# A change to a kernel

A Trainium2 kernel in raw Bass. Each change is traced through the code before it is run; then its result is given, and at the end why.

## The inputs

From the reference program:

~~~python
kernel_name = 'mk_adaln_ffn_d2_seqx_r4_7b47c7'
~~~

The reference program's inputs, by name, type and shape:

~~~text
x: float32 [16, 256, 256]
fside_16xSxS_0: float32 [16, 256, 256]
cond_64: float32 [16, 64]
mask_BxS_bk0: bool [16, 256]
L0_cond_g_in: float32 [256]
L0_cond_null_attn_bias: float32 [16]
L0_cond_Wq: float32 [256, 1024]
L0_cond_Wkv: float32 [256, 128]
L0_cond_Wo: float32 [1024, 256]
L0_cond_g_out: float32 [256]
L0_ffn_router_w: float32 [8, 256]
L0_ffn_W1: float32 [8, 256, 1024]
L0_ffn_b1: float32 [8, 1024]
L0_ffn_W2: float32 [8, 1024, 256]
L0_ffn_b2: float32 [8, 256]
L1_cond_wt: float32 [8, 256]
L1_cond_wg: float32 [8, 64]
L1_cond_w_gate: float32 [8, 256, 128]
L1_cond_w_up: float32 [8, 256, 128]
L1_cond_w_down: float32 [8, 128, 256]
L1_cond_sw_gate: float32 [256, 256]
L1_cond_sw_up: float32 [256, 256]
L1_cond_sw_down: float32 [256, 256]
L1_ffn_gate_w: float32 [8, 256]
L1_ffn_gate_b: float32 [8]
L1_ffn_expert_w: float32 [8, 256, 256]
L1_ffn_expert_b: float32 [8, 256]
~~~

## The kernel

This version passes the check below. Parts that the changes do not touch are left out, as marked.

~~~python
import numpy as np
def kernel_body(
    nc, x, side, cond_t, null_kv, mask, g_in, null_bias, wq, wkv, wo, router_t,
    w1, b1, w2, b2, wt_t, wg_t, moe_gate, moe_up, moe_down, sw_gate, sw_up, sw_down,
    gate_w_t, gate_b, expert_w_t, expert_b, g_out, out,
):
    from contextlib import ExitStack
    import concourse.bass as bass
    from concourse import mybir
    F32 = mybir.dt.float32
    BF16 = mybir.dt.bfloat16
    F16 = mybir.dt.float16
    I32 = mybir.dt.int32
# ... lines 14 to 16 left out
    AXX = mybir.AxisListType.X
    P = 128
    B, S, D = 16, 256, 256
    KD = D // P
    NB = S // P
    T = B * S
    NC = T // P
    H, DH = 16, 64
    INNER = H * DH
    NPAIR = H // 2
    W0, W1C = 1 + P, 1 + S
    SW = W0 + W1C
    EPS = 1e-5
    BIG = float(2.0 ** 100)
    QL = S // 4
    KEY0 = S - QL
    LW = QL + 1
    NTW = B // 2
    E0, FF = 8, 1024
    NF = FF // P
# ... lines 37 to 45 left out
    E2 = 8
    RT = 3
# ... lines 48 to 51 left out
    with ctx:
        def sb(name, shape, dt=F32):
            return ctx.enter_context(nc.sbuf_tensor(name, shape, dt))
        def sem(name):
            return ctx.enter_context(nc.semaphore(name))
        psum = ctx.enter_context(nc.psum_tensor("psum", [P, 8, 512], F32))
        bank = [psum[:, k, :] for k in range(8)]
        tokens = sb("tokens", [P, NC, D])
        big_w = sb("big_w", [P, E0 * KD * FF])
        arena = sb("arena", [P, 23216])
# ... lines 62 to 64 left out
            def take(self, *shape, rows=P):
                n = int(np.prod(shape))
                ap = self.base[0:rows, self.at:self.at + n]
                self.at += n
                assert self.at <= self.base.shape[1], self.at
                if len(shape) == 2:
                    ap = ap.rearrange("p (a b) -> p a b", b=shape[1])
                if len(shape) == 3:
                    ap = ap.rearrange("p (a b c) -> p a b c", b=shape[1], c=shape[2])
                return ap
        ident = sb("ident", [P, P])
        ones = sb("ones", [P, P])
        before = sb("before", [P, P])
# ... lines 78 to 81 left out
        ones_bf = sb("ones_bf", [P, P], BF16)
# ... lines 83 to 87 left out
        nb_bc = sb("nb_bc", [P, H])
# ... lines 89 to 96 left out
        A = Arena(arena)
# ... lines 98 to 106 left out
        L = Arena(arena)
        L.at = A.at
        bias = A.take(H, SW)
# ... lines 110 to 117 left out
        NSIM, NPR, NPN, NPT = 4, 2, 4, 4
# ... lines 119 to 128 left out
        bias_l = L.take(NPAIR, LW)
# ... lines 130 to 134 left out
        q_l = L.take(NPAIR, P)
        k_l = L.take(2, LW)
# ... lines 137 to 139 left out
        pt_l = [L.take(NPAIR * P) for _ in range(2)]
# ... lines 141 to 273 left out
        Y.at = max(G.at, E0 * NF * D + Z.at)
# ... lines 275 to 296 left out
        X = Arena(big_w)
        X.at = V.at
        y_null = units[:, :, :].rearrange("p a b -> p (a b)")[:, 0:2 * D].bitcast(F32).rearrange("p (a d) -> p a d", a=2)
        ew_s = X.take(KD, E2, D)
        EBW = E2 * D // P
        eb_rows = X.take(E2 * D // 2).bitcast(BF16)
# ... lines 303 to 306 left out
        gb_bc = X.take(E2)
        NU = NC // 2
        N = Arena(arena)
        p_s = N.take(NC, D)
# ... lines 311 to 316 left out
        N.at = NC * D
# ... lines 318 to 320 left out
        c_mid = [N.take(M1) for _ in range(RT)]
        c_midt = [N.take(M1) for _ in range(RT)]
        c_y = [N.take(D) for _ in range(RT)]
        N.at = NC * D
        yk = [N.take(2 * NB, D) for _ in range(RT)]
        z_s = [N.take(NB, D) for _ in range(RT)]
        z_t = [N.take(KD, S) for _ in range(RT)]
# ... lines 328 to 344 stand in the diff
        gnm = Q.take(NC)
        gex = Q.take(NC, E1)
# ... lines 347 to 368 left out
        leak = [Q.take(S) for _ in range(NSH)]
        gu = [Q.take(2 * S) for _ in range(NSH)]
        mid = [[Q.take(S) for _ in range(NSH)] for _ in range(2)]
        token2_i = sb("token2_i", [P, NC], I32)
# ... lines 373 to 385 stand in the diff
        ld_w = sem("ld_w")
        ld_bias = sem("ld_bias")
# ... lines 388 to 392 left out
        ld_v = sem("ld_v")
        const = sem("const")
        gconst = sem("gconst")
        early = sem("early")
# ... lines 397 to 405 stand in the diff
        xnorm = sem("xnorm")
        x_ps = sem("x_ps")
# ... lines 408 to 433 left out
        h_st = [sem(f"h_st{k}") for k in range(4)]
# ... lines 435 to 456 left out
        y_st = [sem(f"y_st{k}") for k in range(2)]
# ... lines 458 to 481 left out
        c_yc = sem("c_yc")
        d_z1 = sem("d_z1")
# ... lines 484 to 490 stand in the diff
        d_exp = sem("d_exp")
        d_ok = sem("d_ok")
        d_e = sem("d_e")
        d_ge = sem("d_ge")
        d_r1 = sem("d_r1")
        d_res = sem("d_res")
        d_all = sem("d_all")
# ... lines 498 to 503 left out
        d_got = [sem(f"d_got{k}") for k in range(3)]
        d_st = [sem(f"d_st{k}") for k in range(3)]
# ... lines 506 to 515 stand in the diff
            eng.sem_inc(held)
        NSETUP = 8
# ... lines 518 to 525 left out
        def more_gates(eng):
            eng.wait_ge(d_all, 1)
            return eng.value_load(many_i[0:1, 0:1], min_val=0, max_val=1) == 1
        eb_in = sem("eb_in")
        eb_ok = sem("eb_ok")
        eb_set = sem("eb_set")
        NEB = 3
# ... lines 533 to 539 stand in the diff
        def unit(v):
            c = 4 * v if v < NU // 2 else 4 * (v - NU // 2) + 1
            return slice(c, c + NB + 1, NB), (c, c + NB)
        NULL_UNITS = {11: (0, 1), 12: (2, 3), 13: (4, 5), 14: (6, 7)}
# ... lines 544 to 551 stand in the diff
                eng.tensor_tensor(leak[q], gu[q][:, 0:S], leak[q], ALU.subtract).then_inc(a_lkd, 1)
                hold(eng, a_lkd, 2 * b + q + 1)
# ... lines 554 to 564 stand in the diff
                    sp.dma_start(x2[:, cs, :], xr[:, cs, :]).then_inc(ld_x2[u], 16)
            def load_shared():
# ... lines 567 to 571 left out
                ):
                    sp.dma_start(dst, src).then_inc(ld_v, 16)
            sp.dma_start(mask_u8, mask).then_inc(ld_mask, 16)
            for t in range(2):
                sp.dma_start(x_l[t * QL:(t + 1) * QL, :, :], late_x[t, KEY0:S, :, :]).then_inc(ld_x[0], 16)
            for dst, src in (
                (gin[:, :], g_in), (wkv_r, wkv.rearrange("(k p) n -> p k n", p=P)),
                (wq_s, wq.rearrange("(k p) n -> p k n", p=P)), (nb_bc[:, :], null_bias.partition_broadcast(P)),
                (nk_col[0:DH, :], null_kv[0:1, :].rearrange("a d -> d a")),
                (nk_col[DH:P, :], null_kv[0:1, :].rearrange("a d -> d a")),
                (nv_col[0:DH, :], null_kv[1:2, :].rearrange("a d -> d a")),
                (nv_col[DH:P, :], null_kv[1:2, :].rearrange("a d -> d a")),
                (gout[:, :], g_out), (router[:, :, :], router_t.rearrange("(k p) e -> p k e", p=P)),
            ):
# ... lines 586 to 591 stand in the diff
                    sp.dma_start(tokens[:, k * n:(k + 1) * n, :], xr[:, k * n:(k + 1) * n, :]).then_inc(ld_x[k], 16)
                sp.dma_start(null_v[0:1, :], null_kv[1:2, :]).then_inc(ld_bias, 16)
                sp.dma_start(bias[:, :, 1:W0], side[:, 0:P, 0:P].rearrange("h q k -> q h k")).then_inc(ld_bias, 16)
                sp.dma_start(bias[:, :, W0 + 1:SW], side[:, P:S, :].rearrange("h q k -> q h k")).then_inc(ld_bias, 16)
# ... lines 596 to 599 left out
                with sp.Fori(0, NC // 4) as r:
                    for u in range(4):
                        sp.wait_ge(hnorm, 4 * r + u + 1)
                        sp.dma_start(h_dram[bass.ds((4 * r + u) * P, P), :], h_n[u]).then_inc(h_st[u], 16)
                load_x()
# ... lines 605 to 611 stand in the diff
                sp.dma_start(wo_s, wo.rearrange("(j p) n -> p j n", p=P)).then_inc(ld_wo, 16)
                sp.dma_start(big_w[:, :], w1).then_inc(ld_w1, 16)
                sp.wait_ge(hnorm, NTW + 1)
                sp.dma_start(h_late[0:1, :], h_l[0:1, NTW, :]).then_inc(l_hs, 16)
                sp.dma_start(h_late[1:, :].rearrange("(c p) d -> p c d", p=P), h_l[:, 0:NTW, :]).then_inc(l_hs, 16)
                sp.wait_ge(l_ht, (NTW + 2) // 2)
                sp.wait_ge(l_hs, 32)
# ... lines 619 to 627 left out
            outr = out.rearrange("(c p) d -> p c d", p=P)
# ... lines 629 to 631 left out
            def store_tiles(tiles, rows, late):
                def store_tile(i, u):
                    sp.wait_ge(dn_ev, i + 1 + 2)
                    sp.dma_start(rows[bass.ds(i * P, P), :], y_s[u]).then_inc(y_st[u], 16)
# ... lines 636 to 662 left out
            sp.wait_ge(ld_v, 16 * NLD2)
# ... lines 664 to 666 left out
            ):
                sp.dma_start(dst, src).then_inc(eb_in if dst is eb_f else ld_v, 16)
            sp.wait_ge(eb_ok, 7)
            for n in range(NEB):
                sp.dma_start(eb_rows[n:n + 1, :].rearrange("a (p k) -> a p k", k=EBW), eb_part[n]).then_inc(eb_set, 16)
            with sp.Fori(0, TILES2 // RT) as r:
# ... lines 673 to 690 stand in the diff
        @block.gpsimd
        def _(pool):
            pool.memset(ident[:, :], 0.0).then_inc(const, 1)
            pool.memset(ones[:, :], 1.0).then_inc(const, 1)
            pool.memset(ones_bf[:, :], 1.0).then_inc(const, 1)
# ... lines 696 to 719 left out
            with pool.If(general):
                pool.sem_inc(normed, NPR)
# ... lines 722 to 729 left out
                pool.wait_ge(ld_bias, 48)
                for c0 in (1, W0 + 1 + P):
                    pool.affine_select(out=bias[:, :, c0:c0 + P], in_=bias[:, :, c0:c0 + P], compare_op=ALU.is_ge, fill=-BIG,
                                       base=0, pattern=[[0, H], [-1, P]], channel_multiplier=1).then_inc(gconst, 1)
                pool.wait_ge(gsetup, NGSETUP)
                pool.sem_inc(gconst, 1)
                with pool.Fori(0, B) as b:
# ... lines 737 to 743 stand in the diff
                        pool.wait_ge(gconst, 1)
                    rows = bias_l[t * QL:(t + 1) * QL, :, 0:QL]
                    pool.affine_select(out=rows, in_=rows, compare_op=ALU.is_ge, fill=-BIG, base=0,
                                       pattern=[[0, NPAIR], [-1, QL]], channel_multiplier=1).then_inc(gconst, 1)
# ... lines 748 to 750 left out
                for t in range(2):
                    pool.iota(seq_i[t * QL:(t + 1) * QL, :], [[2 * KEY0, NTW]], base=(t + 1) * KEY0, channel_multiplier=0).then_inc(slots, 1)
                pool.wait_ge(slots, 3)
                pool.iota(row_i[:, :], [[KEY0, B]], base=-CAPACITY, channel_multiplier=1).then_inc(slots, 1)
                pool.wait_ge(gsetup, 5)
                for t in range(2):
                    pool.tensor_copy(bias_p[t][:, :, QL], bias_l[:, :, QL]).then_inc(slots, 1)
                pool.wait_ge(slots, 6)
                def masked_bias(c, first):
                    for t in range(2):
                        if not first:
                            hold(pool, l_sub, 2 * c - 1 + t)
                        pool.tensor_tensor(bias_p[t][:, :, 0:QL], bias_l[:, :, 0:QL],
                                           pen_l[:, bass.ds(2 * c + t, 1), :].broadcast_to([P, NPAIR, QL]), ALU.add).then_inc(l_bp, 1)
# ... lines 765 to 767 left out
            def gather_rows(dst, rows, idx, done):
                pool.indirect_dma_start(dst, None, rows, bass.IndirectOffsetOnAxis(ap=idx, axis=0)).then_inc(done, 16)
# ... lines 770 to 824 left out
        def _(pe):
            pe.sem_inc(g_ps, 2)
            b_s, b_t, b_pv, b_a, b_b = bank[0:2], bank[2:4], bank[4:6], bank[6], bank[7]
            def project_x(b, first):
# ... lines 829 to 841 left out
                for j in range(4):
                    bk = (b_a, b_b)[j % 2]
# ... lines 844 to 866 left out
            def qk(b, s):
                g, bk = b * H + s, b_s[s % 2]
                half = slice(DH * (s % 2), DH * (s % 2) + DH)
# ... lines 870 to 879 left out
            def turn(b, s):
                g, bk = b * H + s, b_t[s % 2]
# ... lines 882 to 934 left out
            def project_late_kv(c):
                pe.wait_ge(x_ev, c + 1)
                for k in range(KD):
                    pe.matmul(bank[7][:, 2 * P:3 * P], wk_s[:, k, :], xt_l[:, k, :], start=k == 0, stop=k == KD - 1)
                for t in range(2):
                    for k in range(KD):
                        mm = pe.matmul(bank[7][0:QL, 3 * P + t * DH:3 * P + (t + 1) * DH], xt_l[:, k, t * QL:(t + 1) * QL],
                                       wv_s[:, k, :], start=k == 0, stop=k == KD - 1)
                mm.then_inc(k_ps, 1)
            def project_late_q(c):
                for j in range(NPAIR):
                    for k in range(KD):
                        mm = pe.matmul(bank[j // 4][:, (j % 4) * P:(j % 4 + 1) * P], wq_s[:, k, j * P:(j + 1) * P], xt_l[:, k, :],
                                       start=k == 0, stop=k == KD - 1)
# ... lines 949 to 961 stand in the diff
                    mm = pe.transpose(bank[4 + j // 4][0:LW, (j % 4) * P:(j % 4 + 1) * P], ex_l[t][:, j, :], ident[:, :])
                mm.then_inc(l_t, 1)
# ... lines 964 to 970 stand in the diff
                    mm = pe.matmul(bk[:, 0:D], lhs(j), wo_s[:, j, :], start=j == 0, stop=j == NPAIR - 1)
                mm.then_inc(o_ps, 1)
            def attend_late(c, first, last):
# ... lines 974 to 981 left out
                if not last:
                    pe.wait_ge(v_ev, c + 1)
                    turn_late_x(c + 1)
                pe.wait_ge(l_sub, 2 * c + 1)
# ... lines 986 to 995 stand in the diff
                if not last:
                    if not first:
# ... lines 998 to 1048 left out
            def numbers(cells, n):
                assert E0 == E1 == E2
                return nc.values_load_multi_w_load_instructions(
                    cells, engines=[mybir.EngineType.PE], min_val=0, max_val=E0 - 1,
                    skip_runtime_bounds_check_because="a place among 8, or how many of 7 comparisons hold")[1]
# ... lines 1054 to 1203 left out
            def shared_down(b, u):
                pe.wait_ge(a_md, 2 * b + 2)
                if not isinstance(b, int) or b > 0:
                    pe.wait_ge(a_dc, b)
                for n in range(NB):
                    for q in range(NSH):
                        mm = pe.matmul(bank[6][:, n * D:(n + 1) * D], mid[u][q][:, n * P:(n + 1) * P], md_s[:, E1 + q, :],
                                       start=q == 0, stop=q == NSH - 1)
                mm.then_inc(a_d, 1)
            def shared(b, alone=False):
                for q in range(NSH):
                    shared_up(b, q, b == 0)
                if not alone:
                    shared_down(b - 1, (b - 1) % 2)
# ... lines 1218 to 1285 left out
            def choice_step(i, u, turn_no, e_down, e_up):
                static = isinstance(i, int)
# ... lines 1288 to 1308 left out
            def turn_z(b, u):
                pe.wait_ge(d_z, b + 1)
                if not isinstance(b, int) or b > 0:
                    pe.wait_ge(d_ztc, 2 * b)
                for k in range(KD):
                    for n in range(NB):
                        mm = pe.transpose(bank[0][:, k * S + n * P:k * S + (n + 1) * P], z_s[u][:, n, k * P:(k + 1) * P], ident[:, :])
                mm.then_inc(d_zt, 1)
# ... lines 1317 to 1370 stand in the diff
                    for n in range(NB):
                        o = bank[2 + e % 2][:, n * D:(n + 1) * D]
                        for k in range(KD):
                            pe.matmul(o, z_t[0][:, k, n * P:(n + 1) * P], ew_s[:, k, e, :], start=k == 0, stop=False)
                        mm = pe.matmul(o, ones_bf[:, :], eb_rows[:, e * D:(e + 1) * D], start=False, stop=True)
                    mm.then_inc(d_e, 1)
# ... lines 1377 to 1381 left out
        def _(act):
            act.sem_inc(t_eva, 1)
            b_a, b_b = bank[6], bank[7]
            def copies(b):
                act.wait_ge(x_ps, b + 1)
                act.copy(xn_t[:, :, 1:1 + S], b_a.rearrange("p (k t) -> p k t", k=KD)).then_inc(x_ev, 1)
                act.wait_ge(k_ps, b + 1)
                act.copy(k_t[:, 1:1 + S], b_b[:, 0:S]).then_inc(k_ev, 1)
                for j in range(4):
                    act.wait_ge(q_ps, 4 * b + j + 1)
                    act.copy(q_t[:, 2 * j:2 * j + 2, :], (b_a, b_b)[j % 2].rearrange("p (a t) -> p a t", a=2)).then_inc(q_ev, 1)
            def attend(b, more):
                for s in range(H):
# ... lines 1395 to 1397 left out
                    for n, (c0, c1) in enumerate(((0, W0), (W0, SW))):
                        a = act.activation(pr[:, s % NPR, c0:c1], sim[:, s % NSIM, c0:c1], ACT.Exp,
                                           bias=nmax[:, s % NSIM, n:n + 1], scale=-1.0,
# ... lines 1401 to 1490 left out
            def relu_half(j):
                e = act.value_load(tile_e[0:1, bass.ds(j, 1)], min_val=0, max_val=E0 - 1)
                hold(act, t_ps, j + 1)
                for f in range(NF // 2):
                    a = act.activation(act_t[:, f, :], bank[3][:, f * P:(f + 1) * P], ACT.Relu,
                                       bias=b1_s[:, bass.ds(e * NF + f, 1)])
# ... lines 1497 to 1514 left out
            def copy_shared(b):
                act.wait_ge(a_d, b + 1)
                act.copy(p_s[:, unit(b)[0], :], bank[6].rearrange("p (n d) -> p n d", n=NB)).then_inc(a_dc, 1)
# ... lines 1518 to 1525 left out
            def shared(b, alone=False):
                for q in range(NSH):
                    copy_up(b, q)
                if not alone:
                    copy_shared(b - 1)
# ... lines 1531 to 1543 left out
            act.copy(iota_rep, iota_f[:, :].unsqueeze(2).broadcast_to([P, P, NTC])).then_inc(rep_ok, 1)
            act.wait_ge(lsub, 2)
            act.activation(gex, gex, ACT.Exp, scale=0.5).then_inc(lexp, 1)
# ... lines 1547 to 1549 left out
            def choice_step(i, u, turn_no):
                static = isinstance(i, int)
                if not static or i < TILES2:
                    act.wait_ge(c_g, i + 1)
                    act.copy(c_gt[u], bank[0][:, 0:D].rearrange("p (k t) -> p k t", k=KD)).then_inc(c_gc, 1)
                if not static or 4 <= i:
# ... lines 1556 to 1559 left out
                    act.copy(c_y[w], bank[5][:, 0:D]).then_inc(c_yc, 1)
                if not static or 1 <= i < TILES2 + 1:
                    v = (u - 1) % RT
                    act.wait_ge(c_up, i)
                    act.copy(c_leak[v], bank[2 + v][:, 0:M1]).then_inc(c_lk, 1)
            for i in range(3 * RT):
                choice_step(i, i % RT, i // RT)
            with act.Fori(3, TILES2 // RT) as r:
                for u in range(RT):
# ... lines 1569 to 1624 stand in the diff
        @block.vector
        def _(dve):
            dve.sem_inc(dn_ev, 2)
            dve.sem_inc(t_evd, 1)
# ... lines 1629 to 1631 left out
            dve.tensor_reduce(early_f[:, :], mv[:, :, 0:KEY0], mybir.AxisListType.XY, ALU.max).then_inc(early, 1)
            dve.wait_ge(early, 1)
            dve.tensor_copy(early_i[:, :], early_f[:, :]).then_inc(early, 1)
            def scale_weights():
# ... lines 1636 to 1639 left out
                for k in range(KD):
                    dve.tensor_scalar(wq_s[:, k, :], wq_s[:, k, :], gin[:, k:k + 1], DH ** -0.5, ALU.mult, ALU.mult).then_inc(setup, 1)
# ... lines 1642 to 1644 left out
                    dve.tensor_scalar(wv_s[:, k, :], wkv_r[:, k, DH:], gin[:, k:k + 1], None, ALU.mult).then_inc(setup, 1)
# ... lines 1646 to 1728 left out
            def attend_late(c, first, last):
                at = [0]
# ... lines 1731 to 1765 left out
            def late_attention():
# ... lines 1767 to 1771 left out
                for c in range(NTW):
                    st = dve.bn_aggr(mv_l[:, c, :], st_l[:, c, :])
# ... lines 1774 to 1780 stand in the diff
                dve.tensor_scalar(pen_l, pen_u8.rearrange("p (b k) -> p b k", b=B), BIG, -BIG, ALU.mult, ALU.add).then_inc(gsetup, 1)
                dve.wait_ge(xsd, 1)
                dve.reciprocal(rstd_l[:, 0:NTW], rstd_l[:, 0:NTW]).then_inc(gch0, 1)
# ... lines 1784 to 1787 left out
                dve.wait_ge(gsetup, 5)
# ... lines 1789 to 1802 left out
                dve.reciprocal(rstd_l, rstd_l).then_inc(gch0, 1)
                dve.wait_ge(gch0, end + 2)
                for c in range(NTW + 1):
                    dve.tensor_scalar(h_l[:, c, :], o_l[:, c, :], mv_l[:, c, 0:1], rstd_l[:, c:c + 1], ALU.subtract, ALU.mult).then_inc(hnorm, 1)
            steps = [0]
            def link(ins):
                steps[0] += 1
                ins.then_inc(dch, 1)
# ... lines 1811 to 1815 left out
            def general_routing():
# ... lines 1817 to 1834 left out
                def search():
                    half = NC // 2
                    b5 = [P, half, NCAND, E0]
                    larger = cmp_s[:, 0:NCAND * E0 * NC].rearrange("p (c k e) -> p c k e", c=NC, k=NCAND)
                    def step(r):
                        at = [0]
                        def chain(ins):
# ... lines 1842 to 1932 left out
            def late_routing():
                b9, b8 = [P, NTW + 1, E0], [P, NTW, E0]
                rows = psum[:, 0:2, :].rearrange("p a f -> p (a f)")
# ... lines 1936 to 2256 left out
            def choice_step(i, u):
                static = isinstance(i, int)
# ... lines 2259 to 2274 left out
            def sum_choices(b, u, turn_no):
# ... lines 2276 to 2280 left out
                for k in range(2):
                    if k:
                        hold(dve, d_z1, b + 1)
                    for n in range(NB):
                        base = z_s[u][:, n, :] if k else p_s[:, bass.ds(b * NB + n, 1), :].rearrange("p a d -> p (a d)")
                        m = dve.scalar_tensor_tensor(z_s[u][:, n, :], yk[u][:, 2 * n + k, :], w_k[:, k, bass.ds(b * NB + n, 1)], base,
                                                     ALU.mult, ALU.add)
                        if n == NB - 1:
# ... lines 2289 to 2341 stand in the diff
                                             ).then_inc(d_res if c else d_r1, 1)
                    yield
# ... lines 2344 to 2365 stand in the diff
                for u in range(RT):
# ... lines 2367 to 2374 stand in the diff
                    if e == 0 and not first:
                        hold(dve, d_st[0], 16 * b + 16 * len(range(0, B, RT)))
                    if e:
                        hold(dve, f_r, E2 * b + e)
                    for n in range(NB):
                        base = res[0][:, n, :] if e else x2[:, bass.ds(b * NB + n, 1), :].rearrange("p a d -> p (a d)")
                        m = dve.scalar_tensor_tensor(res[0][:, n, :], ge[e % 2][:, n, :], gate[:, bass.ds(b, 1), e], base, ALU.mult, ALU.add)
                    m.then_inc(f_r, 1)
                hold(dve, f_r, E2 * b + E2)
                dve.sem_inc(d_res, 1)
# ... lines 2385 to 2390 stand in the diff
def kernel(**inputs):
# ... lines 2392 to 2430 left out
~~~

## The check

Each version is built for the chip and then run in the instruction-level simulator with its race detector on. The run must end, and the outputs must be finite and agree with the reference within bounds. A version can fail by a data race, a semaphore race, a deadlock, NaN or inf, wrong values, a read of memory that it has not written, or a refusal by the build. The simulator fills memory that was never written with NaN and refuses most reads of bytes that still belong to an earlier tile. The race detector takes semaphore waits and drains, with what follows from them, as order. Queue order serves between TensorE's matmuls and transposes, except in the row-tile case below; on another engine it does not order a compute instruction's write after an earlier compute instruction's read, whatever the distance. It also counts as data races, when nothing orders them, two engines on one PSUM bank and 32-partition quadrant, reads included; two matmuls from different row tiles of one tiling mode into one bank and quadrant; and two Pool instructions in which different Q7 cores both read or both write the same 16 partitions, the cores being counted from each operand's start partition. A wait on an engine's compute instruction covers its earlier compute instructions. Most reads of SBUF or PSUM bytes last written under another tensor's name are refused, padding included.

## Change 1, to the kernel above

~~~diff
--- before.py
+++ after.py
@@ -328,17 +328,20 @@
         ge = [N.take(NB, D) for _ in range(2)]
         res = [N.take(NB, D) for _ in range(RT)]
         pooled = N.take(KD)
-        flog = N.take(E2)
-        ftop = N.take(8)
-        fnm = N.take(1)
-        fkeep = N.take(E2)
-        fex = N.take(E2)
-        fsum = N.take(1)
-        fgate = N.take(E2)
+        flog = [N.take(E2) for _ in range(RT)]
+        ftop = [N.take(8) for _ in range(RT)]
+        fdiff = [N.take(1) for _ in range(RT)]
+        gsort = [N.take(2) for _ in range(RT)]
+        gb_half = N.take(E2)
+        flogs = N.take(B, E2)
         gate = N.take(B, E2)
-        gsort = [N.take(8) for _ in range(RT)]
-        fcnt = N.take(1)
-        feq = N.take(1)
+        flower = N.take(B, E2)
+        feq1 = N.take(B, E2)
+        feq2 = N.take(B, E2)
+        fmax1 = N.take(B)
+        fmax2 = N.take(B)
+        fcnt1 = N.take(B)
+        fcnt2 = N.take(B)
         fmany = N.take(1)
         Q = Arena(arena[:, E0 * NF * D:])
         glog = Q.take(NC, E1)
@@ -373,13 +376,13 @@
         pos_k_i = sb("pos_k_i", [P, NC, 2], I32)
         hi_k_i = Q.take(2 * NC).bitcast(I32).rearrange("p (c k) -> p c k", k=2)
         tile_e2, row_tok2 = tile_e, row_tok
-        d_top = sb("d_top", [P, 8], mybir.dt.uint32)
-        d_ids = [sb(f"d_ids{k}", [P, 8], I32) for k in range(RT)]
+        d_top = [sb(f"d_top{k}", [P, 8], mybir.dt.uint32) for k in range(RT)]
         many_i = sb("many_i", [P, 1], I32)
         h_dram = nc.dram_tensor("h_sorted_from", [T, D], F32, kind="Internal").ap()
         h_late = nc.dram_tensor("h_late", [1 + B * QL, D], F32, kind="Internal").ap()
         y_late = nc.dram_tensor("y_late", [TILES_L * P, D], F32, kind="Internal").ap()
         x1_dram = nc.dram_tensor("x1", [T, D], F32, kind="Internal").ap()
+        z_kept = nc.dram_tensor("z_kept", [B, P, KD * S], F32, kind="Internal").ap()
         y2_dram = nc.dram_tensor("y2_sorted", [TILES2 * P, D], F32, kind="Internal").ap()
         y_dram = nc.dram_tensor("y_sorted", [TILES * P, D], F32, kind="Internal").ap()
         ld_x = [sem(f"ld_x{k}") for k in range(4)]
@@ -397,9 +400,6 @@
         gsetup = sem("gsetup")
         gch0 = sem("gch0")
         slots = sem("slots")
-        l_hs = sem("l_hs")
-        l_bp = sem("l_bp")
-        l_pen = sem("l_pen")
         setup = sem("setup")
         xvar = sem("xvar")
         xsd = sem("xsd")
@@ -484,7 +484,10 @@
         d_z = sem("d_z")
         d_zt = sem("d_zt")
         d_ztc = sem("d_ztc")
-        d_keep = sem("d_keep")
+        d_keep = [sem(f"d_keep{k}") for k in range(RT)]
+        d_back = sem("d_back")
+        d_log = sem("d_log")
+        d_gt = sem("d_gt")
         d_lg = sem("d_lg")
         d_ch = sem("d_ch")
         d_sub = sem("d_sub")
@@ -506,10 +509,9 @@
         held = sem("held")
         rep_ok = sem("rep_ok")
         ld_vg = sem("ld_vg")
-        null_got = sem("null_got")
-        nch = sem("nch")
         l_sub, l_e, l_p, l_t, l_tc, l_pv = simmed, exped, normed, turned, pt_ev, pv
         l_ac, l_oc, l_ht, l_htc, l_lg, late_qk = at_ev, o_ev, h_ps, h_ev, lg_ps, scores
+        l_hs, l_bp, l_pen, null_got = h_st
         lt_ps, lt_ev, l_in, l_out, l_rows, l_beat, l_won, l_rep = cpart, csum, tie_in, tie_ps, recip, at_done, last_ps, v_ps
         def hold(eng, s, value):
             eng.wait_ge(s, value)
@@ -533,7 +535,6 @@
         NLD2 = 6
         NLDG = 5
         NLD3 = 3
-        NCH = 10
         block = ctx.enter_context(nc.Block())
         SH_X, SH_T, SH_G = 4, 10, 12
         SH_L = 6
@@ -544,8 +545,6 @@
         UNIT_CHUNKS = [c for v in range(NU) for c in unit(v)[1]]
         def up_bank(b):
             return 4 if isinstance(b, int) and b >= SH_G else 1
-        def late_shared(s):
-            return range(SH_G, SH_G + 2) if s == 0 else range(SH_G + 1 + s, min(SH_G + 2 + s, B))
         def shared_products(eng, b, u):
             for q in range(NSH):
                 hold(eng, a_lk, 3 * (2 * b + q + 1))
@@ -554,11 +553,11 @@
                 eng.tensor_tensor(mid[u][q], leak[q], gu[q][:, S:], ALU.mult).then_inc(a_md, 1)
         @block.sync
         def _(sp):
-            for s in h_st + y_st:
+            for s in y_st:
                 sp.sem_inc(s, 16)
             xr = x.rearrange("(c p) d -> p c d", p=P)
             late_x = x.rearrange("(c t s) d -> t s c d", t=2, s=S)
-            late_side = side.rearrange("(j t) q k -> t q j k", t=2)
+            late_side = side.rearrange("(m t u) q k -> t u q m k", t=2, u=2)
             def load_x():
                 for u in range(4):
                     cs = slice(u * NC // 4, (u + 1) * NC // 4)
@@ -586,6 +585,8 @@
                 sp.dma_start(dst, src).then_inc(ld_w, 16)
             general = branch(sp)
             with sp.If(general):
+                for s in h_st:
+                    sp.sem_inc(s, 16)
                 sp.wait_ge(ld_x[0], 32)
                 for k in range(4):
                     n = NC // 4
@@ -605,7 +606,8 @@
             with sp.Else():
                 for t in range(2):
                     rows = slice(t * QL, (t + 1) * QL)
-                    sp.dma_start(bias_l[rows, :, 0:QL], late_side[t, KEY0:S, :, KEY0:S]).then_inc(ld_bias, 16)
+                    for u in range(2):
+                        sp.dma_start(bias_l[rows, u * NPAIR // 2:(u + 1) * NPAIR // 2, 0:QL], late_side[t, u, KEY0:S, :, KEY0:S]).then_inc(ld_bias, 16)
                     sp.dma_start(v_l[QL:LW, t, :], null_kv[1:2, :]).then_inc(ld_bias, 16)
                 sp.dma_start(pen_u8.rearrange("p (b k) -> p b k", b=B),
                              mask.rearrange("a (b s) -> (a b) s", s=S)[:, KEY0:S].partition_broadcast(P)).then_inc(l_pen, 16)
@@ -673,18 +675,20 @@
                 for u in range(RT):
                     sp.wait_ge(c_yc, RT * r + u + 1)
                     sp.dma_start(y2_dram[bass.ds((RT * r + u) * P, P), :], c_y[u]).then_inc(c_st[u], 16)
-            def store_sequence(b, u):
-                sp.wait_ge(d_res, b + 1)
-                sp.dma_start(outr[:, bass.ds(b * NB, NB), :], res[u]).then_inc(d_st[u], 16)
-            with sp.Fori(0, B // RT) as r:
-                for u in range(RT):
-                    store_sequence(RT * r + u, u)
-            for b in range(B - B % RT, B):
-                store_sequence(b, b % RT)
+            for b in range(B + 2):
+                if b < B:
+                    sp.wait_ge(d_ztc, 2 * b + 2)
+                    sp.dma_start(z_kept[b], z_t[b % RT].rearrange("p k t -> p (k t)")).then_inc(d_keep[b % RT], 16)
+                if b >= 2:
+                    sp.wait_ge(d_res, b - 1)
+                    sp.dma_start(outr[:, (b - 2) * NB:(b - 1) * NB, :], res[(b - 2) % RT]).then_inc(d_st[(b - 2) % RT], 16)
             for u in range(RT):
                 sp.wait_ge(d_st[u], 16 * len(range(u, B, RT)))
+                sp.wait_ge(d_keep[u], 16 * len(range(u, B, RT)))
             with sp.If(more_gates(sp)):
                 with sp.Fori(0, B) as b:
+                    hold(sp, d_e, 2 * B + E2 * b)
+                    sp.dma_start(z_t[0].rearrange("p k t -> p (k t)"), z_kept[bass.ds(b, 1)].rearrange("a p d -> p (a d)")).then_inc(d_back, 16)
                     sp.wait_ge(d_res, B + b + 1)
                     sp.dma_start(outr[:, bass.ds(b * NB, NB), :], res[0]).then_inc(d_st[0], 16)
                 sp.wait_ge(d_st[0], 16 * (len(range(0, B, RT)) + B))
@@ -737,7 +741,7 @@
                     for s in range(H):
                         norm_head(b, s)
             with pool.Else():
-                pool.wait_ge(ld_bias, 64)
+                pool.wait_ge(ld_bias, 96)
                 pool.wait_ge(const, NCONST)
                 for t in range(2):
                     if t:
@@ -949,13 +953,11 @@
                     if j % 4 == 3:
                         mm.then_inc(q_ps, 1)
             def late_scores(c, t):
-                for a in range(2):
-                    bk = bank[2 * t + a]
-                    for j in range(4):
-                        for u in range(2):
-                            half = slice(u * DH, (u + 1) * DH)
-                            mm = pe.matmul(bk[half, j * LW:(j + 1) * LW], q_l[half, 4 * a + j, t * QL:(t + 1) * QL],
-                                           k_l[half, t, :], start=True, stop=True)
+                for j in range(NPAIR):
+                    for u in range(2):
+                        half, m, to = slice(u * DH, (u + 1) * DH), j // 2, slice(j % 2 * QL, (j % 2 + 1) * QL)
+                        mm = pe.matmul(bank[2 * t + u][to, m * LW:(m + 1) * LW], q_l[half, j, t * QL:(t + 1) * QL],
+                                       k_l[half, t, :], start=True, stop=True)
                 mm.then_inc(late_qk, 1)
             def turn_late(t):
                 for j in range(NPAIR):
@@ -964,7 +966,7 @@
             def weigh_late(t):
                 for u in range(2):
                     mm = pe.matmul(bank[6][u * DH:(u + 1) * DH, :].rearrange("p (j q) -> p j q", q=QL), v_l[0:LW, t, :],
-                                   pt_l[t][0:LW, :].rearrange("p (j u q) -> p j u q", u=2, q=QL)[:, :, u, :], start=True, stop=True)
+                                   pt_l[t][0:LW, u * NPAIR * QL:(u + 1) * NPAIR * QL].rearrange("p (j q) -> p j q", q=QL), start=True, stop=True)
                 mm.then_inc(l_pv, 1)
             def project_late_o(bk, lhs):
                 for j in range(NPAIR):
@@ -986,10 +988,10 @@
                 if not first:
                     pe.wait_ge(l_ac, 2 * c)
                     project_late_o(bank[0], lambda j: at_l[:, j, :])
+                if not last:
+                    project_late_kv(c + 1)
                 pe.wait_ge(l_p, 2 * c + 1)
                 turn_late(0)
-                if not last:
-                    project_late_kv(c + 1)
                 pe.wait_ge(l_tc, 2 * c + 1)
                 pe.wait_ge(v_ev, c + 1)
                 weigh_late(0)
@@ -1317,54 +1319,57 @@
             def gate_logits(b):
                 pe.wait_ge(d_ztc, 2 * b + 2)
                 if not isinstance(b, int) or b > 0:
-                    pe.wait_ge(d_ok, b)
+                    pe.wait_ge(d_log, b)
                 for k in range(KD):
                     mm = pe.matmul(bank[1][:, 0:E2], pooled[:, k:k + 1].broadcast_to([P, P]), gw_s[:, k, :],
                                    start=k == 0, stop=k == KD - 1)
                 mm.then_inc(d_lg, 1)
+            def gated_bias(b, choice, e):
+                if not isinstance(b, int) or b > 0:
+                    pe.wait_ge(d_ge, 2 * b - 1 + choice)
+                pe.matmul(bank[2 + choice].rearrange("p (n d) -> p n d", n=NB), ones_bf[:, :],
+                          eb_rows[:, bass.ds(e * D, D)].unsqueeze(1).broadcast_to([P, NB, D]), start=True, stop=False)
             def gated(b, u, choice, n, e):
-                if n == 0 and (not isinstance(b, int) or b > 0):
-                    pe.wait_ge(d_ge, 2 * b - 1 + choice)
                 o = bank[2 + choice][:, n * D:(n + 1) * D]
                 for k in range(KD):
-                    pe.matmul(o, z_t[u][:, k, n * P:(n + 1) * P], ew_s[:, k, bass.ds(e, 1), :].rearrange("p a d -> p (a d)"),
-                              start=k == 0, stop=False)
-                mm = pe.matmul(o, ones_bf[:, :], eb_rows[:, bass.ds(e * D, D)], start=False, stop=True)
+                    mm = pe.matmul(o, z_t[u][:, k, n * P:(n + 1) * P], ew_s[:, k, bass.ds(e, 1), :].rearrange("p a d -> p (a d)"),
+                                   start=False, stop=n == NB - 1 and k == KD - 1)
                 if n == NB - 1:
                     mm.then_inc(d_e, 1)
             def experts_of(b, u):
                 hold(pe, d_ok, b + 1)
-                return numbers(d_ids[u][0:1, 0:2], 2)
+                return numbers(d_top[u][0:1, 0:2].bitcast(I32), 2)
             def gated_step(b, u):
                 static = isinstance(b, int)
                 front, back, v = not static or b < B, not static or b >= 2, (u - 2) % RT
                 if back:
                     ids = experts_of(b - 2, v)
+                    gated_bias(b - 2, 0, ids[0])
                     gated(b - 2, v, 0, 0, ids[0])
                 if front:
                     turn_z(b, u)
                 if back:
                     gated(b - 2, v, 0, 1, ids[0])
+                    gated_bias(b - 2, 1, ids[1])
+                    for n in range(NB):
+                        gated(b - 2, v, 1, n, ids[1])
                 if front:
                     gate_logits(b)
-                if back:
-                    for n in range(NB):
-                        gated(b - 2, v, 1, n, ids[1])
             pe.wait_ge(c_yc, TILES2)
             pe.wait_ge(ld_v, 16 * (NLD2 + NLD3))
             pe.wait_ge(eb_set, 16 * NEB)
+            for s in range(SH_G, NU):
+                shared(s, alone=s == SH_G)
+            shared_down(NU - 1, (NU - 1) % 2)
             for b in range(RT):
-                for s in late_shared(b):
-                    shared(s, alone=s == SH_G)
                 gated_step(b, b)
-            shared_down(B - 1, (B - 1) % 2)
             with pe.Fori(1, B // RT) as r:
                 for u in range(RT):
                     gated_step(RT * r + u, u)
             for b in range(B - B % RT, B + 2):
                 gated_step(b, b % RT)
             def every_expert(b, first):
-                pe.wait_ge(d_keep, B + b + 1)
+                pe.wait_ge(d_back, 16 * b + 16)
                 for e in range(E2):
                     if not first or e >= 2:
                         pe.wait_ge(d_ge, 2 * B + E2 * b + e - 1)
@@ -1569,56 +1574,50 @@
                     choice_step(RT * r + u, u, r)
             for i in range(TILES2, TILES2 + 4):
                 choice_step(i, i % RT, i // RT)
-            def copy_z(b, u):
+            def copy_z(b, u, turn_no):
+                if not isinstance(b, int) or b >= RT:
+                    hold(act, d_keep[u], 16 * turn_no)
                 act.wait_ge(d_zt, b + 1)
                 for k in range(KD):
                     act.activation(z_t[u][:, k, :], bank[0][:, k * S:(k + 1) * S], ACT.Copy,
                                    accum_out=pooled[:, k:k + 1]).then_inc(d_ztc, 1)
-            def gates(b):
+            def gates(b, u):
                 act.wait_ge(d_sub, b + 1)
-                act.activation(fex, flog, ACT.Exp, bias=fnm[:, 0:1]).then_inc(d_exp, 1)
+                act.activation(fdiff[u], ftop[u][:, 1:2], ACT.Tanh, bias=ftop[u][:, 0:1], scale=-1.0)
+                act.copy(flogs[:, bass.ds(b, 1), :].rearrange("p a e -> p (a e)"), flog[u]).then_inc(d_exp, 1)
             def gelu(b, c):
                 act.wait_ge(d_e, 2 * b + c + 1)
                 if not isinstance(b, int) or b > 0:
                     act.wait_ge(d_r1 if c == 0 else d_res, b)
                 act.activation(ge[c].rearrange("p n d -> p (n d)"), bank[2 + c], ACT.Gelu).then_inc(d_ge, 1)
-            def keep_z(b, u):
-                act.wait_ge(d_ztc, 2 * b + 2)
-                act.copy(p_s[:, bass.ds(b * NB, NB), :], z_t[u]).then_inc(d_keep, 1)
-            def gated_step(b, u):
+            def gated_step(b, u, turn_no):
                 static = isinstance(b, int)
-                front, back = not static or b < B, not static or b >= 2
-                if front:
-                    copy_z(b, u)
-                if back:
-                    gelu(b - 2, 0)
-                if front:
-                    gates(b)
-                if back:
-                    gelu(b - 2, 1)
-                if front:
-                    keep_z(b, u)
+                if not static or 1 <= b < B + 1:
+                    gates(b - 1, (u - 1) % RT)
+                if not static or b < B:
+                    copy_z(b, u, turn_no)
+                if not static or b >= 2:
+                    for c in range(2):
+                        gelu(b - 2, c)
+            for s in range(SH_G, NU):
+                shared(s, alone=s == SH_G)
+            copy_shared(NU - 1)
             for b in range(RT):
-                for s in late_shared(b):
-                    shared(s, alone=s == SH_G)
-                gated_step(b, b)
-            copy_shared(B - 1)
+                gated_step(b, b, 0)
             with act.Fori(1, B // RT) as r:
                 for u in range(RT):
-                    gated_step(RT * r + u, u)
+                    gated_step(RT * r + u, u, r)
             for b in range(B - B % RT, B + 2):
-                gated_step(b, b % RT)
+                gated_step(b, b % RT, b // RT)
             def every_expert(b, first):
-                if not first:
-                    act.wait_ge(d_e, 2 * B + E2 * b)
-                act.copy(z_t[0], p_s[:, bass.ds(b * NB, NB), :]).then_inc(d_keep, 1)
                 for e in range(E2):
                     act.wait_ge(d_e, 2 * B + E2 * b + e + 1)
                     if not first or e >= 2:
                         act.wait_ge(f_r, E2 * b + e - 1)
                     act.activation(ge[e % 2].rearrange("p n d -> p (n d)"), bank[2 + e % 2], ACT.Gelu).then_inc(d_ge, 1)
             with act.If(more_gates(act)):
-                act.wait_ge(d_keep, B)
+                act.wait_ge(d_ch, 11)
+                act.activation(flower, flower, ACT.Exp, scale=2.0).then_inc(d_exp, 1)
                 every_expert(0, True)
                 with act.Fori(1, B) as b:
                     every_expert(b, False)
@@ -1774,7 +1773,8 @@
                 st.then_inc(xvar, 1)
                 scale_weights()
                 for t in range(2):
-                    dve.tensor_copy(bias_l[t * DH:(t + 1) * DH, :, QL], nb_bc[t * DH:(t + 1) * DH, t:H:2]).then_inc(gsetup, 1)
+                    dve.tensor_copy(bias_l[t * DH:(t + 1) * DH, :, QL].rearrange("p (u m) -> p u m", u=2),
+                                    nb_bc[t * DH:(t + 1) * DH, :].rearrange("p (m t u) -> p t u m", t=2, u=2)[:, t, :, :]).then_inc(gsetup, 1)
                 dve.tensor_copy(k_l[:, :, QL], nk_col[:, 0:1].broadcast_to([P, 2])).then_inc(gsetup, 1)
                 dve.tensor_scalar(at_null, ones[:, :], nv_col[:, 0:1], None, ALU.mult).then_inc(gsetup, 1)
                 dve.wait_ge(l_pen, 16)
@@ -2289,53 +2289,26 @@
                             m.then_inc(d_z if k else d_z1, 1)
                         yield
             def gates(b, u):
-                at = [0]
-                def glink(ins):
-                    at[0] += 1
-                    ins.then_inc(d_ch, 1)
-                def gwait():
-                    hold(dve, d_ch, 1 + NCH * b + at[0])
                 hold(dve, d_lg, b + 1)
-                glink(dve.scalar_tensor_tensor(flog, bank[1][:, 0:E2], 1.0 / S, gb_bc, ALU.mult, ALU.add))
+                dve.scalar_tensor_tensor(flog[u], bank[1][:, 0:E2], 0.5 / S, gb_half, ALU.mult, ALU.add).then_inc(d_log, 1)
                 yield
-                gwait()
-                glink(dve.max(ftop, flog))
+                hold(dve, d_log, b + 1)
+                dve.max(ftop[u], flog[u]).then_inc(d_sub, 1)
                 yield
-                gwait()
-                dve.tensor_scalar(fnm, ftop[:, 0:1], -1.0, None, ALU.mult).then_inc(d_sub, 1)
-                dve.tensor_scalar(fkeep, flog, ftop[:, 1:2], None, ALU.is_ge)
-                dve.tensor_tensor(feq, ftop[:, 0:1], ftop[:, 1:2], ALU.is_equal)
-                glink(dve.max_index(d_top[:, :], ftop, flog))
+                hold(dve, d_sub, b + 1)
+                dve.max_index(d_top[u][:, :], ftop[u], flog[u]).then_inc(d_ok, 1)
                 yield
-                gwait()
-                dve.tensor_copy(d_ids[u][:, :], d_top[:, :])
-                glink(dve.tensor_reduce(fcnt, fkeep, AXX, ALU.add))
-                yield
-                gwait()
-                glink(dve.tensor_tensor(fcnt, fcnt, feq, ALU.add))
                 hold(dve, d_exp, b + 1)
-                glink(dve.tensor_tensor(fex, fex, fkeep, ALU.mult))
-                yield
-                gwait()
-                glink(dve.tensor_tensor(fmany, fmany, fcnt, ALU.max))
-                glink(dve.tensor_reduce(fsum, fex, AXX, ALU.add))
-                yield
-                gwait()
-                glink(dve.reciprocal(fsum, fsum))
-                yield
-                gwait()
-                glink(dve.tensor_scalar(fgate, fex, fsum[:, 0:1], None, ALU.mult))
-                yield
-                gwait()
-                dve.tensor_copy(gate[:, bass.ds(b, 1), :].rearrange("p a e -> p (a e)"), fgate)
-                dve.max(gsort[u], fgate).then_inc(d_ok, 1)
-                assert at[0] == NCH, at[0]
+                dve.tensor_scalar(gsort[u][:, 0:1], fdiff[u], 0.5, 0.5, ALU.mult, ALU.add)
+                dve.tensor_scalar(gsort[u][:, 1:2], fdiff[u], -0.5, 0.5, ALU.mult, ALU.add).then_inc(d_gt, 1)
             def weigh(b, u, turn_no):
                 row = x2[:, bass.ds(b * NB, NB), :]
                 for c in range(2):
                     hold(dve, d_ge, 2 * b + c + 1)
                     if c == 0 and (not isinstance(b, int) or b >= RT):
                         hold(dve, d_st[u], 16 * turn_no)
+                    if c == 0:
+                        hold(dve, d_gt, b + 1)
                     if c:
                         hold(dve, d_r1, b + 1)
                     dve.scalar_tensor_tensor(res[u], ge[c], gsort[u][:, c:c + 1], res[u] if c else row, ALU.mult, ALU.add
@@ -2344,22 +2317,39 @@
             def gated_step(b, u, turn_no):
                 static, v = isinstance(b, int), (u - 2) % RT
                 sums = sum_choices(b + 1, (u + 1) % RT, turn_no + (u + 1) // RT) if not static or b + 1 < B else iter(())
-                chain = gates(b, u) if not static or b < B else iter(())
+                chain = gates(b - 1, (u - 1) % RT) if not static or 1 <= b < B + 1 else iter(())
                 outs = weigh(b - 2, v, turn_no - (u < 2)) if not static or b >= 2 else iter(())
-                for first, then, times in ((chain, sums, 4), (chain, outs, 1), (chain, chain, 9), (outs, outs, 2), (sums, sums, 4)):
+                for first, then, times in ((chain, sums, 3), (sums, chain, 1), (outs, outs, 2), (sums, sums, 1)):
                     for _ in range(times):
                         next(first, None)
                         next(then, None)
+            at = [0]
+            def glink(ins):
+                at[0] += 1
+                ins.then_inc(d_ch, 1)
+                dve.wait_ge(d_ch, at[0])
+            be = [P, B, E2]
+            def look_for_ties():
+                dve.wait_ge(d_exp, B)
+                glink(dve.tensor_reduce(fmax1, flogs, AXX, ALU.max))
+                glink(dve.tensor_tensor(feq1, flogs, fmax1.unsqueeze(2).broadcast_to(be), ALU.is_equal))
+                glink(dve.scalar_tensor_tensor(flower, feq1, -BIG, flogs, ALU.mult, ALU.add))
+                dve.tensor_reduce(fcnt1, feq1, AXX, ALU.add)
+                glink(dve.tensor_reduce(fmax2, flower, AXX, ALU.max))
+                glink(dve.tensor_tensor(feq2, flower, fmax2.unsqueeze(2).broadcast_to(be), ALU.is_equal))
+                glink(dve.tensor_reduce(fcnt2, feq2, AXX, ALU.add))
+                glink(dve.tensor_tensor(fcnt2, fcnt1, fcnt2, ALU.add))
+                glink(dve.tensor_reduce(fmany, fcnt2, AXX, ALU.max))
+                dve.tensor_scalar(many_i[:, :], fmany, 2.0, None, ALU.is_gt).then_inc(d_all, 1)
+            dve.wait_ge(ld_v, 16 * (NLD2 + NLD3))
             dve.wait_ge(a_md, NSH * SH_G)
-            dve.memset(fmany, 0.0).then_inc(d_ch, 1)
-            dve.wait_ge(d_ch, 1)
-            dve.wait_ge(ld_v, 16 * (NLD2 + NLD3))
-            for b in range(RT):
-                for s in late_shared(b):
-                    shared_products(dve, s, s % 2)
-                if b == 0:
+            dve.tensor_scalar(gb_half, gb_bc, 0.5, None, ALU.mult)
+            for s in range(SH_G, NU):
+                shared_products(dve, s, s % 2)
+                if s == NU - 2:
                     for _ in sum_choices(0, 0, 0):
                         pass
+            for b in range(RT):
                 gated_step(b, b, 0)
             dve.wait_ge(a_dc, NU)
             with dve.Fori(1, B // RT) as r:
@@ -2367,8 +2357,8 @@
                     gated_step(RT * r + u, u, r)
             for b in range(B - B % RT, B + 2):
                 gated_step(b, b % RT, b // RT)
-            dve.wait_ge(d_ch, 1 + NCH * B)
-            dve.tensor_scalar(many_i[:, :], fmany, 2.0, None, ALU.is_gt).then_inc(d_all, 1)
+                if b == B:
+                    look_for_ties()
             def every_expert(b, first):
                 for e in range(E2):
                     hold(dve, d_ge, 2 * B + E2 * b + e + 1)
@@ -2385,6 +2375,14 @@
             with dve.If(more_gates(dve)):
                 for u in range(RT):
                     dve.wait_ge(d_st[u], 16 * len(range(u, B, RT)))
+                glink(dve.scalar_tensor_tensor(feq2, fcnt1.unsqueeze(2).broadcast_to(be), 1.5, feq2, ALU.is_lt, ALU.mult))
+                glink(dve.tensor_tensor(feq1, feq1, feq2, ALU.add))
+                glink(dve.tensor_tensor(flower, flogs, fmax1.unsqueeze(2).broadcast_to(be), ALU.subtract))
+                dve.wait_ge(d_exp, B + 1)
+                glink(dve.tensor_tensor(gate, flower, feq1, ALU.mult))
+                glink(dve.tensor_reduce(fmax2, gate, AXX, ALU.add))
+                glink(dve.reciprocal(fmax2, fmax2))
+                glink(dve.tensor_tensor(gate, gate, fmax2.unsqueeze(2).broadcast_to(be), ALU.mult))
                 every_expert(0, True)
                 with dve.Fori(1, B) as b:
                     every_expert(b, False)
~~~

### Trace

1. The hunks in order.
- Arena N: `flog`, `ftop`, `fdiff`, `gsort` become three deep; `gb_half`, `flogs`, `flower`, `feq1/2`, `fmax1/2`, `fcnt1/2` are new.
- `d_top` is per slot, `d_ids` goes, DRAM `z_kept` is new.
- Semaphores: `d_keep[3]`, `d_back`, `d_log`, `d_gt` added; `nch` gone; `l_hs, l_bp, l_pen, null_got = h_st`.
- SP: the `h_st` preset moves into `If(general)`, bias loads are permuted, and z stores and z reloads are added.
- Pool: `ld_bias` 64 becomes 96.
- PE: late scores and weights are permuted, `project_late_kv(c + 1)` moves up, the expert bias goes first, `gate_logits` goes last, and the shared units run before gating.
- ACT: Tanh gates, one step later.
- DVE: permuted null bias, shorter gate chain, batched tie search.

2. Late bias layout. A query pair j and half u hold head 2j+u. New scores use m=j//2 and partition half j%2, in bank 2t+u, so head = 4m+2(j%2)+u. The load `"(m t u) q k -> t u q m k"` puts head 4m+2t+u at rows t, index 4u+m. For j=5, u=1: head 11, rows 64..127, bank 2t+1, column block 2, index 6; the load gives 8+2+1=11 at index 6. The null column uses the same `(m t u)` split. Equal.

3. Weights. `turn_late` puts index 4u+m at columns (4u+m)*128, with partition (j%2)*64+q inside. The slice `u*NPAIR*QL` = 512u read as (j q) gives j=2m+j%2, and the output half u of bank 6 matches `wo_s[:, j]`. Correct.

4. Are two row tiles in one bank and quadrant? The row tile follows u, and so does the bank (2t+u). Each bank sees one row tile, with both column halves. For two matmuls, the Trainium skill's PSUM page forbids different row tiles of one tiling mode sharing a bank and quadrant at the same time, and these do not, so this is clear. Each matmul is a complete product, so clearing bits loses nothing.

5. `ld_bias` in the Else: per t two bias loads and one `v_l` load, 3*2*16=96. It agrees with the Pool wait.

6. Aliased `h_st`. Can a preset of 16 meet `dve.wait_ge(l_pen, 16)`? The preset now sits in `If(general)`, and the printed `l_*` uses sit in the Else. `h_st` exists before the assignment. The uses of `null_got` are left out.

7. `project_late_kv(c + 1)` now precedes `pe.wait_ge(l_p, 2 * c + 1)`. It waits `x_ev` c+2. `v_ev` c+1 was waited before `turn_late_x(c + 1)`, so the old values in bank 7 were evacuated. Whether the evacuating engine copies x before waiting for `l_t` is in left-out lines; no printed line forms a cycle.

8. Arena size: N after `res` is 8192+3072+1536+1536+1024+1536=16896. The new small arrays sum to 2+24+24+3+6+8+5*128+64+1=772, ending at 17668 of 23216. They fit, and overlap Q at offsets 512..1284; Q's `glog`, `gnm`, `gex` end at 544. What else is there is left out; it cannot be decided, though `leak`, `gu`, `mid` come after 22 left-out lines.

9. `gb_half`: written on DVE after `ld_v`; then `shared_products` holds `a_lkd`, a DVE increment later than it, before `gates(0)` reads it. Ordered.

10. Shared order: PE, ACT and DVE each run units 12..15 and then gating. DVE runs `sum_choices(0)` after unit 14; sequence 0 needs chunks 0 and 1, units 0 and 8, already copied. PE's `turn_z(0)` comes after its shared units and wants `d_z` 1. No cycle.

11. Gate algebra: logits are halved by `0.5 / S` and `gb_half`. Tanh(ftop0-ftop1) is tanh of half the true difference, so 0.5±0.5*tanh are the two-way softmax gates. In the tie path Exp takes `scale=2.0` on half logits. Correct.

12. Step b=5. DVE: `d_lg` 5 from PE step 4, flog[1], `d_log` 5, max, `d_sub` 5, max_index, `d_ok` 5, `d_exp` 5 from ACT's `gates(4)`, first in ACT step 5. ACT then needs `d_zt` 6 from PE step 5, which needs `d_z` 6 from DVE step 4. PE's `gate_logits(5)` needs `d_log` 5, given in DVE step 5. `weigh(3)` needs `d_ge` 7, from ACT `gelu(3,0)`. Progress. Step 1 starts with `gates(0)`; step 16 has `gates(15)`; step 17 only the back half.

13. Generators: `gates` has three yields; three pulls plus the fourth from `(sums, chain, 1)` run it to the end. `sums` gets 3+1+2 pulls for its four parts.

14. Slot reuse. `z_s[(b+1)%3]` was last read by `turn_z(b-2)`; `d_lg` b covers it. `z_t[u]`: `d_keep[u]` at 16*turn (b=3: 16; b=15: 80, stores 0,3,6,9,12), and PE's reads are covered by `gelu(b-3,1)` in ACT's previous step. `flog[u]` and `fdiff[u]` are covered by `d_exp` and `d_sub`. `gsort[u]` is read after `d_gt` b+1. `d_top[u]` is rewritten after `d_lg` b+4, behind PE's load.

15. Expert accumulation: `gated_bias` writes 512 columns with `start=True` in bank 2 or 3, then four products add with `start=False`. This is one bank exactly, and the clearing happens once. `d_ge` 2b-1+choice: for b=1, choice 0 needs 1, `gelu(0,0)`. Right. The n=0 half has no stop of its own, the bank's one stop being on the last product of n=1; the PSUM page says `last_mm` has no effect on hardware.

16. Ties: `glink` counts 8 in `look_for_ties`, then 11 after `flower`; ACT waits `d_ch` 11 and DVE waits `d_exp` 17. `d_exp` 16 is reachable in step 16. `fcnt1` without an increment is covered by later waited links. A tie for first (2+1=3) only takes the fallback, where `is_lt 1.5` drops the second set.

17. Fallback: SP waited every `d_st` and `d_keep`, so `gelu(15)` and `weigh(15)` are done before the reload, and `d_back` carries that to PE. For b≥1 `d_e` 32+8b guards `z_t[0]`.

18. Forecast: no printed line fails. The riskiest new access is the z store against ACT's rewrite of `z_t[u]`, closed by `hold(act, d_keep[u], 16 * turn_no)`. The remaining doubt is the earlier late projection and the Q overlap, both resting on left-out lines. A pass is expected.

Verdict before the run: it passes the check (chance of passing: 73 in 100).

### Result

The version passed the check.

## Why change 1 passed

A near version failed with a data race:

~~~text
RaceCondition: Single-core race (core 0)
READ(arena) without proper synchronization with prior op WRITE(arena) that updates h_st2 to 32, but this READ only waited on h_st2 >= 16. The prior op is SDMA packets on HWDGE queue of SP (qSPDynamicHW) engines 0,1,2,3,4,5,6,7,8,9,10,11,12,13,14,15 (#19 on engine 0).
Prior Instruction I-155 :  SP DMACopy out=[dt.uint8@arena_set+76396:[[92864, 128], [64, 16], [1, 64]]] in=[dt.uint8@mask_set+192:[[0, 128], [256, 16], [1, 64]]] queue=qSPDynamicHW mode=Copy oob_is_err=True cce_op=AluOpType.bypass single_packet=False ant_dge_precooked=True  update:S[h_st2]+=16
[cut]
~~~

From that version to this one:

~~~diff
--- before.py
+++ after.py
@@ -554,5 +554,5 @@
         @block.sync
         def _(sp):
-            for s in h_st + y_st:
+            for s in y_st:
                 sp.sem_inc(s, 16)
             xr = x.rearrange("(c p) d -> p c d", p=P)
@@ -586,4 +586,6 @@
             general = branch(sp)
             with sp.If(general):
+                for s in h_st:
+                    sp.sem_inc(s, 16)
                 sp.wait_ge(ld_x[0], 32)
                 for k in range(4):
~~~

The riskiest place is the reuse `l_hs, l_bp, l_pen, null_got = h_st`. It makes `l_pen` the same semaphore as `h_st[2]`. In the Else path the mask load into `pen_u8` adds 16 to it, and `dve.wait_ge(l_pen, 16)` stands before the `tensor_scalar` that turns `pen_u8` into `pen_l`.

The near version ran `for s in h_st + y_st: sp.sem_inc(s, 16)` at the start of the SP block, before the branch. The preset alone then met the wait, and the load finished at 32. The message says this: the write "updates h_st2 to 32, but this READ only waited on h_st2 >= 16". Its source, `mask_set+192` with 64 columns for 16 sequences, is the `KEY0:S` slice of the mask. The reading instruction is cut; it is likely that `tensor_scalar`.

This version presets only `y_st` up front and puts `for s in h_st: sp.sem_inc(s, 16)` inside `sp.If(general)`. In the Else path `l_pen` starts at 0, so 16 means that the whole load has landed. `l_hs` gains likewise: its wait for 32 stands for two DMAs of 16, and a preset would have let one DMA and the preset meet it (not run).

The deciding rule is the message's: where nothing else orders the read after the load, the wait must reach the value that the write brings. The Trainium skill's DMA page adds that only the full count means all data landed.

On a chip. No chip run of this version is shown, and a pass in the simulator leaves that open.

The trace in hindsight. The forecast was right. Step 6 decided it: it asked whether a preset of 16 could meet `dve.wait_ge(l_pen, 16)` and closed that with the move into `If(general)`, the very lines by which the near version differs. It did not extend the question to the wait for 32 on `l_hs`. One detail of step 1 is false: `gsort` does not become three deep. It was already `[N.take(8) for _ in range(RT)]`, and it only shrinks from 8 to 2 elements per slot; `fdiff` is new. 

Recounted and confirmed: `ld_bias` 3*2*16=96, the small arrays 772 ending at 17668, eight links and then 11, `d_keep` 80 for sequence 15.

The late projection order in step 7 and the overlap with Q in step 8 rested on left-out lines, as did the uses of `null_got` in step 6. The pass settles these for the simulator's run only. The pass does not show whether the tie fallback of steps 16 and 17 was taken.

To carry over. When semaphores of one branch are reused under new names in the other, check that every preset increment sits inside the branch that needs it, and compare each wait in the other branch with the preset plus its DMA increments.
